# A change to a kernel

A Trainium2 kernel in raw Bass. Each change is traced through the code before it is run; then its result is given, and at the end why.

## The inputs

The reference program's inputs, by name, type and shape:

~~~text
x: float32 [6250, 256]
src: int32 [106250]
dst: int32 [106250]
edge_weight: float32 [106250]
L0_gnn_weight: float32 [256, 256]
L0_gnn_bias: float32 [256]
L1_gnn_W: float32 [256, 256]
L1_gnn_b: float32 [256]
L1_gnn_mag_w: float32 [1, 256]
L1_gnn_mag_b: float32 [1]
L1_gnn_attn_w: float32 [1, 512]
L2_gnn_W: float32 [256, 256]
L2_gnn_a: float32 [1, 512]
L3_gnn_w_neigh: float32 [256, 256]
L3_gnn_w_self: float32 [256, 256]
L3_gnn_b_self: float32 [256]
~~~

## The kernel

This version passes the check below. Parts that the changes do not touch are left out, as marked.

~~~python
from contextlib import ExitStack
import concourse.bass as bass
from concourse import mybir
P = 128
F32 = mybir.dt.float32
BF16 = mybir.dt.bfloat16
I32 = mybir.dt.int32
ALU = mybir.AluOpType
ACT = mybir.ActivationFunctionType
AX = mybir.AxisListType
N, D, E = 6250, 256, 106250
NB = -(-N // P)
TAIL = N - (NB - 1) * P
ET = -(-E // P)
EC = -(-ET // P)
W = D + 3
AUX, AUX2, AUX3 = D, D + 1, D + 2
RING = 16
HALF = RING // 2
S_REAL = ET + NB - 1
ITERS = -(-S_REAL // RING)
S = ITERS * RING
assert S - S_REAL <= 1
SH = S // 2
UN = 7
assert ITERS % 2 == 1
assert NB % UN == 0 and SH <= 512 and TAIL > 96
OUTER = NB // UN
ACC_BANKS = 4
SLOTS = 40
GR = 20
NG = S // GR
TURNS = S // SLOTS
BATCH = 5
HOTS = 10
CMP = 10
SUBS = GR // BATCH
OWN = 4
BIG = 2e30
LATE = 17
BY_DVE = 5
FINISH = {(4, 6): (0, 1), (5, 3): (2,), (5, 6): (3,), (6, 3): (4,), (6, 6): (5, 6)}
SQ_ACT = 37
CW = S + 4
assert S % SLOTS == 0 and SLOTS == 2 * GR
GR0 = 16
NG0 = S // GR0
SLOTS0 = 3 * GR0
B0 = GR0 // 2
HOTS0 = 8
assert S % GR0 == 0 and SLOTS0 * W <= NB * D and 4 * OWN <= SLOTS
FAR = 1 << 20
MIN_NORM, LN_EPS = 1e-15, 1e-5
CLIP = 0.99999988079071044921875
MAX_BALL = 1.0 - 1e-5
LAYERS = 4
def gnn_program(nc, x, src, dst, edge_weight, w0, bias0, w1, b1, mag_w, mag_b, attn_w, w2, a2,
                w_neigh, w_self, b_self, out):
    with ExitStack() as ctx:
        def sb(name, shape, dt=F32):
            return ctx.enter_context(nc.sbuf_tensor(name, shape, dt))
        sems = {}
        def sem(name):
            if name not in sems:
                sems[name] = ctx.enter_context(nc.semaphore(name))
            return sems[name]
        X = sb("X", [P, NB, D])
        H = sb("H", [P, NB, W])
        A = sb("A", [P, NB, W])
        G = sb("G", [P, RING, W])
# ... lines 71 to 82 left out
        iota_part = sb("iota_part", [P, 1])
        ident = sb("ident", [P, P])
        wT = {n: sb(n, [P, 2, w]) for n, w in (("w0T", D), ("w1T", W), ("w2T", D + 2), ("wnT", D), ("wsT", D))}
        zero_col = sb("zero_col", [P, 1])
# ... lines 87 to 104 left out
        table = nc.dram_tensor("table", [NB * P, W], F32, kind="Internal").ap()
        rows_dram = nc.dram_tensor("rows_dram", [S, P], BF16, kind="Internal").ap()
        cuts_dram = nc.dram_tensor("cuts_dram", [S, P + 1], BF16, kind="Internal").ap()
        links_dram = nc.dram_tensor("links_dram", [3, CW], BF16, kind="Internal").ap()
        own_dram = nc.dram_tensor("own_dram", [P, S], F32, kind="Internal").ap()
        x_dram = nc.dram_tensor("x_dram", [NB * P, D], F32, kind="Internal").ap()
        psum = ctx.enter_context(nc.psum_tensor("psum", [P, 8, 512], F32))
# ... lines 112 to 116 left out
        def col(name):
            if name not in ncol:
                ncol[name] = len(ncol)
                assert len(ncol) <= 36
            return cols[:, ncol[name], :]
        def colb(name, b):
            c = col(name)
            return c[:, bass.ds(b, 1)]
        a_flat = A[:, :, :].rearrange("p b w -> p (b w)")
        h_flat = H[:, :, :].rearrange("p b w -> p (b w)")
# ... lines 127 to 135 left out
        JW = D + GR0 // 2
# ... lines 137 to 142 left out
        RSW = NG * (P + 1)
# ... lines 144 to 160 left out
        def en(name):
            return e_flat[:, e_names.index(name) * GR0:(e_names.index(name) + 1) * GR0]
# ... lines 163 to 168 left out
        link_in = e_flat[0:1, 8 * GR + 2:9 * GR + 2]
        link_out = e_flat[0:1, 9 * GR + 2:10 * GR + 2]
        links = e_flat[0:GR, 10 * GR + 2:10 * GR + 4]
        fall = e_flat[0:1, 10 * GR + 4:10 * GR + 5]
        fade = e_flat[0:1, 10 * GR + 5:10 * GR + 6]
        same_g = e_flat[:, 10 * GR + 6:10 * GR + 8]
# ... lines 175 to 215 left out
        FULL = (ET - 1) // P
        WHOLE = ET - 1 - FULL * P
        REST = E - (ET - 1) * P
        def blocks_at(engine, first, n):
            return nc.values_load_multi_w_load_instructions(
                block_tab[0:1, bass.ds(first, n)], engines=(engine,), min_val=0, max_val=NB - 1,
                skip_runtime_bounds_check_because="set-up clamps the steps' blocks to NB - 1")[1]
        block = ctx.enter_context(nc.Block())
        def part(c):
            return range(c * UN, c * UN + UN)
        def part_of(t, c):
            return t[:, c * UN:c * UN + UN]
        def sweep(eng, chain, step, then=None):
            with eng.Fori(0, OUTER) as i:
                for k in range(UN):
                    ins = step(i * UN + k, k)
                ins.then_inc(chain.sem, 1)
            chain.n += OUTER
            eng.wait_ge(chain.sem, chain.n)
        class Chain:
            def __init__(self, eng, name):
                self.eng, self.sem, self.n, self.turn, self.each = eng, sem(name), 0, None, 0
            def __call__(self, ins):
                ins.then_inc(self.sem, 1)
                self.n += 1
                self.eng.wait_ge(self.sem, self.n if self.turn is None else self.turn * self.each + self.n)
            def loop_begin(self, i, each):
                self.turn, self.each, self.first = i, each, self.n
            def loop_end(self, turns):
                assert self.n - self.first == self.each, self.n - self.first
                self.n = self.first + turns * self.each
                self.turn = None
        def landed(eng, s):
            f = s // B0
            eng.wait_ge(sem(f"batch0_{f % (SLOTS0 // B0)}"), 16 * B0 * (f // (SLOTS0 // B0) + 1))
        def batch_in(eng, q, i, j, ahead=0):
            eng.wait_ge(sem(f"batch_in{j}"), i * (16 * BATCH) + 16 * BATCH * (q * TURNS + 1 + ahead))
        def blk(t, b, lo=0, hi=D):
            if isinstance(b, int):
                return t[:, b, lo:hi]
            return t[:, bass.ds(b, 1), lo:hi].rearrange("p b d -> p (b d)")
        @block.sync
        def _(sp):
            def rows_in(name, dram, t):
                sp.dma_start(t[:, 0:FULL, :], dram[0:FULL * P * P].rearrange("(c p e) -> p c e", c=FULL, p=P)).then_inc(sem("edges_in"), 16)
                sp.dma_start(t[0:WHOLE, FULL, :], dram[FULL * P * P:(ET - 1) * P].rearrange("(p e) -> p e", e=P)).then_inc(sem("edges_in"), 16)
                sp.dma_start(t[WHOLE:WHOLE + 1, FULL, 0:REST], dram[(ET - 1) * P:E].rearrange("(p e) -> p e", p=1)).then_inc(sem("edges_in"), 16)
# ... lines 263 to 286 left out
            def store_table(layer):
                sp.wait_ge(sem("rows_ready"), layer + 1)
                sp.dma_start(table.rearrange("(b p) w -> p b w", p=P), H[:, :, :]).then_inc(sem("table_stored"), 16)
            def store_part(c):
                sp.dma_start(table[c * UN * P:(c + 1) * UN * P, :].rearrange("(b p) w -> p b w", p=P),
                             H[:, c * UN:c * UN + UN, :]).then_inc(sem("table_stored"), 16)
# ... lines 293 to 300 left out
            def keep_x(q, c):
                sp.wait_ge(sem("x_new"), q * NB + c * UN + UN)
                sp.dma_start(x_dram[c * UN * P:(c + 1) * UN * P, :].rearrange("(b p) d -> p b d", p=P),
                             X[:, c * UN:c * UN + UN, :]).then_inc(sem("x_kept"), 16)
            def x_back(q):
                sp.wait_ge(sem("used"), SLOTS + (q + 2) * S)
                for c in range(OUTER):
                    sp.dma_start(X[:, c * UN:c * UN + UN, :], x_dram[c * UN * P:(c + 1) * UN * P, :].rearrange("(b p) d -> p b d", p=P)
                                 ).then_inc(sem(f"x_back{min(c, 1)}"), 16)
# ... lines 310 to 368 left out
        def _(pool):
            pool.iota(iota_i, [[1, S]], base=0, channel_multiplier=0).then_inc(sem("iotas"), 1)
            pool.iota(tno_i, [[P, EC]], base=0, channel_multiplier=1).then_inc(sem("iotas"), 1)
            pool.memset(ident[:, :], 0.0).then_inc(sem("ident_zero"), 1)
            pool.wait_ge(sem("ident_zero"), 1)
            pool.affine_select(out=ident[:, :], in_=ident[:, :], compare_op=ALU.not_equal, fill=1.0, base=0,
                               pattern=[[-1, P]], channel_multiplier=1).then_inc(sem("iotas"), 1)
            def gathers_layer0():
                for s in range(S):
                    if s % B0 == 0 and s >= SLOTS0:
                        pool.wait_ge(sem("used"), SLOTS + s + B0 - SLOTS0)
                    pool.indirect_dma_start(ring0[:, s % SLOTS0, :], None, table,
                                            bass.IndirectOffsetOnAxis(src_tab[:, s:s + 1], 0)
                                            ).then_inc(sem(f"batch0_{s // B0 % (SLOTS0 // B0)}"), 16)
            def gathers(q):
                pool.wait_ge(sem("x_kept"), 16 * OUTER * (q + 1))
                for s in range(S):
                    if s % BATCH == 0:
                        pool.wait_ge(sem("used"), (q + 1) * S + s + BATCH)
                    pool.indirect_dma_start(ring[:, s % SLOTS, :], None, table,
                                            bass.IndirectOffsetOnAxis(src_tab[:, s:s + 1], 0)
                                            ).then_inc(sem(f"batch_in{s // BATCH % (SLOTS // BATCH)}"), 16)
            pool.wait_ge(sem("steps_out"), 16 * (2 * EC + 2))
            pool.memset(A[:, :, :], 0.0).then_inc(sem("sums_zero"), 1)
# ... lines 393 to 398 left out
        def _(pe):
# ... lines 400 to 421 left out
            for h in range(2):
                ins = pe.matmul(psum[0:1, 2 + h, 0:SH], ident[:, P - 1:P], dst_tab[:, h * SH:h * SH + SH],
                                start=True, stop=True)
            ins.then_inc(sem("dst_turned"), 1)
            pe.wait_ge(sem("rows_kept"), 1)
            def turn(n, source, b):
                j = n * NB + b
                if n == 0:
                    pe.wait_ge(sem("v_ready"), 1)
                elif n < 3:
                    pe.wait_ge(sem("normed"), (n - 1) * NB + b + 1)
                else:
                    pe.wait_ge(sem("means"), b + 1)
                pe.wait_ge(sem("turned_kept"), j + 1)
                for c in range(2):
                    ins = pe.transpose(turned[j % 4][:, c * P:c * P + P], source[:, b, c * P:c * P + P], ident[:, :])
                ins.then_inc(sem("turned"), 1)
            def mult(n, weight, width, bias, b):
                j = n * NB + b
                pe.wait_ge(sem("turned_kept"), j + 5)
                pe.wait_ge(sem("product_kept"), j + 1)
                for c in range(2):
                    ins = pe.matmul(product[j % 4][:, 0:width], vT[:, j % UN, c * P:c * P + P], weight[:, c, :],
                                    start=(c == 0), stop=(c == 1 and bias is None))
                if bias is not None:
                    ins = pe.matmul(product[j % 4][:, 0:width], ones_row, bias, start=False, stop=True)
                ins.then_inc(sem("product"), 1)
            def transform(n, source, weight, width, bias=None):
                for b in range(NB + 1):
                    if b < NB:
                        turn(n, source, b)
                    if b:
                        mult(n, weight, width, bias, b - 1)
            def turn_late(b):
                pe.wait_ge(sem("late_kept"), b)
                for c in range(2):
                    ins = pe.transpose(late_turned[:, c * P:c * P + P], H[:, b, c * P:c * P + P], ident[:, :])
                ins.then_inc(sem("late_turned"), 1)
            def mult_late(b):
                pe.wait_ge(sem("late_kept"), b + 1)
                pe.wait_ge(sem("self_in"), b)
                for c in range(2):
                    pe.matmul(late_product, late_v[:, c * P:c * P + P], wT["wsT"][:, c, :], start=(c == 0), stop=False)
                pe.matmul(late_product, ones_row, bias_row["bs"], start=False, stop=True).then_inc(sem("late_product"), 1)
            def sum_step0(s):
                pe.wait_ge(sem("hot_w"), GR + s + 1)
                pe.wait_ge(sem("sum_added"), s + 1)
                pe.matmul(psum[:, s % ACC_BANKS, 0:W], hots0[:, s % HOTS0, :], ring0[:, s % SLOTS0, :],
                          start=True, stop=True).then_inc(sem("used"), 1)
            def sum_step(q, i, k):
                if q < 2:
                    pe.wait_ge(sem("hot_w"), i * SLOTS + ((q + 1) * S + GR + k + 1))
                elif k % BATCH == 0:
                    pe.wait_ge(sem("hot_1"), i * (SLOTS // BATCH) + (k // BATCH + 1))
                    batch_in(pe, q, i, k // BATCH)
                pe.wait_ge(sem("sum_added"), i * SLOTS + ((q + 1) * S + k + 1))
                pe.matmul(psum[:, k % ACC_BANKS, 0:W], hots[:, k % HOTS, :], ring[:, k, :],
                          start=True, stop=True).then_inc(sem("used"), 1)
            def own_row(s, at):
                if s % B0 == 0:
                    pe.wait_ge(sem("hot_f"), s // B0 + 1)
                if s >= 4:
                    pe.wait_ge(sem("own_used"), s - 3)
                pe.matmul(psum[:, 4 + s % 4, 0:D + 1], oht[:, s // B0 % 2, s % B0, :], blk(H, at, 0, D + 1),
                          start=True, stop=True).then_inc(sem("own_row"), 1)
            def sums_layer0():
                pe.wait_ge(sem("own_squares"), 1)
                for g in range(-2, NG0):
                    if g + 2 < NG0:
                        at = blocks_at(mybir.EngineType.PE, (g + 2) * GR0, GR0)
                    for k in range(GR0):
                        if g + 2 < NG0:
                            own_row((g + 2) * GR0 + k, at[k])
                        if g >= 0:
                            sum_step0(g * GR0 + k)
            def own_batch(q, i, h, m, first):
                vs = blocks_at(mybir.EngineType.PE, i * SLOTS + first * BATCH, BATCH)
                if m == 0:
                    pe.wait_ge(sem("own_taken"), i * 2 + (first // SUBS + 1))
                pe.wait_ge(sem("hot_t"), i * (2 * SUBS) + (first + 3))
                for k in range(BATCH):
                    c = m * BATCH + k
                    ins = pe.matmul(psum[:, 4 + h, c * OWN:c * OWN + P], hot_t[:, first % 2, k, :],
                                    u_parts[:, bass.ds(vs[k] * OWN, P)], start=True, stop=True)
                ins.then_inc(sem("own_done"), 1)
            def turn_scores(n):
                pe.wait_ge(sem("scores"), n)
                pe.transpose(psum[0:GR, 4, 0:P], cand, ident[:, :]).then_inc(sem("scores_t"), 1)
            def turn_ends(n):
                pe.wait_ge(sem("ends"), n)
                pe.sem_inc(sem("pe_go"), 1)
                pe.transpose(psum[0:1, 5, 0:GR], run_max[:, P - 1:P], ident[0:GR, 0:GR])
                pe.transpose(psum[0:1, 5, GR:2 * GR], back_max[:, 0:1], ident[0:GR, 0:GR]).then_inc(sem("ends_t"), 1)
            def turn_links(n):
                pe.wait_ge(sem("links"), n)
                pe.sem_inc(sem("pe_go"), 1)
                pe.transpose(psum[0:GR, 6, 0:1], link_in, ident[0:1, 0:1])
                pe.transpose(psum[0:GR, 6, 1:2], link_out, ident[0:1, 0:1]).then_inc(sem("links_t"), 1)
            def turn_maxima(n):
                pe.wait_ge(sem("maxima"), n)
                pe.sem_inc(sem("pe_go"), 1)
                pe.transpose(psum[:, 7, 0:GR], run_max, ident[0:GR, 0:GR]).then_inc(sem("maxima_t"), 1)
            def spread_fade(n):
                pe.wait_ge(sem("fade"), n)
                pe.sem_inc(sem("pe_go"), 1)
                pe.matmul(psum[:, 7, P:P + 1], ones0, fade, start=True, stop=True).then_inc(sem("fade_t"), 1)
            def softmax_sums():
                pe.wait_ge(sem("links_in"), 16 * 5)
                pe.wait_ge(sem("ones0"), 1)
                pe.matmul(psum[:, 7, 2 * P:2 * P + NG], ones0, dst_tab[0:1, 0:S:GR],
                          start=True, stop=True).then_inc(sem("first_dst"), 1)
                turn_scores(1)
                turn_ends(1)
                turn_links(1)
                turn_maxima(1)
                spread_fade(1)
                def turn(i, last):
                    for h in range(2):
                        on = not (last and h)
                        n = i * 2 + (h + 2)
                        for k in range(GR):
                            sum_step(0, i, h * GR + k)
                            if on and k == 8:
                                turn_scores(n)
                            if on and k == 10:
                                turn_ends(n)
                            if on and k == 12:
                                turn_links(n)
                            if on and k == 14:
                                turn_maxima(n)
                        if on:
                            spread_fade(n)
                for i in range(TURNS):
                    turn(i, i == TURNS - 1)
            def scored_sums():
# ... lines 557 to 559 left out
                def turn(i, last):
                    for h in range(2):
                        for k in range(GR):
                            sum_step(1, i, h * GR + k)
                            if not (last and h) and k in (4, 8, 12, 15):
                                m = (4, 8, 12, 15).index(k)
                                own_batch(1, i, 1 - h, m, SUBS + h * SUBS + m)
                for i in range(TURNS):
                    turn(i, i == TURNS - 1)
            def plain_sums():
                pe.wait_ge(sem("table_stored"), 16 + 16 * 3 * OUTER)
                for i in range(TURNS):
                    for k in range(SLOTS):
                        sum_step(2, i, k)
                        b, at = divmod(i * SLOTS + k, LATE)
                        if b < NB and at == 2:
                            turn_late(b)
                        if b < NB and at == 8:
                            mult_late(b)
            sums_layer0()
# ... lines 580 to 587 left out
        def _(act):
            chain = Chain(act, "act_step")
            def func(out_, in_, f, **kw):
                kw.setdefault("bias", zero_col[:, 0:1])
                return act.activation(out_, in_, f, **kw)
            act.sem_inc(sem("turned_kept"), 4)
            act.sem_inc(sem("coef_ready"), 2)
            act.wait_ge(sem("small_consts"), 1)
            def keep_turned(n, b):
                j = n * NB + b
                act.wait_ge(sem("turned"), j + 1)
                if j >= UN:
                    act.wait_ge(sem("product"), j - UN + 1)
                act.copy(vT[:, j % UN, :], turned[j % 4]).then_inc(sem("turned_kept"), 1)
            def weigh0(s):
                act.wait_ge(sem("equal_0"), s + 1)
                if s >= HOTS0:
                    act.wait_ge(sem("used"), SLOTS + s - HOTS0 + 1)
                func(hots0[:, s % HOTS0, :], equal0[:, s % GR0, :], ACT.Identity,
                     scale=coef[:, s // GR0 % 2, s % GR0:s % GR0 + 1]).then_inc(sem("hot_w"), 1)
            def own_hots(f):
                act.wait_ge(sem("hot_n"), f + 1)
                if f >= 2:
                    act.wait_ge(sem("own_row"), (f - 1) * B0)
                act.copy(oht[:, f % 2, :, :].rearrange("p k e -> p (k e)"),
                         hot_n[:, f % 2, :, :].rearrange("p k e -> p (k e)")).then_inc(sem("hot_f"), 1)
            def edge_roots(g):
                act.wait_ge(sem("sn2"), g + 1)
                func(en("sn"), en("sn2"), ACT.Sqrt).then_inc(sem("sn"), 1)
            def edge_logs(g):
                act.wait_ge(sem("sn_clipped"), g + 1)
                func(en("ln_p"), en("clip"), ACT.Ln, bias=tiny[:, 1:2])
                func(en("ln_m"), en("clip"), ACT.Ln, bias=tiny[:, 1:2], scale=-1.0).then_inc(sem("logs"), 1)
# ... lines 621 to 635 left out
            def group_coefs(q, i, h):
                act.wait_ge(sem("z_ready"), i * 2 + (q * NG + h + 1))
                func(cg[h % 2], zg[h % 2], ACT.Exp).then_inc(sem("coef_ready"), 1)
                if q == 0:
                    func(fade, fall, ACT.Exp, bias=zero_col[0:1, 0:1]).then_inc(sem("fade"), 1)
                act.wait_ge(sem("coef_ready"), i * 2 + (q * NG + h + 3))
            def weigh(q, i, t):
                if t % CMP == 0:
                    act.wait_ge(sem("equal_in"), i * (SLOTS // CMP) + (q * (S // CMP) + t // CMP + 1))
                act.wait_ge(sem("used"), i * SLOTS + (SLOTS + (q + 1) * S + t + 1 - HOTS))
                func(hots[:, t % HOTS, :], equal[:, t % GR, :], ACT.Identity,
                     scale=cg[t // GR][:, t % GR:t % GR + 1]).then_inc(sem("hot_w"), 1)
            def dst_rows_in(i, first):
                act.wait_ge(sem("hot_t"), i * (2 * SUBS) + (first + 1))
                act.sem_inc(sem("act_go"), 1)
                m = first % 2
                act.dma_start(dst_rows[:, m, :, :],
                              rows_dram[bass.ds(i * SLOTS + first * BATCH, BATCH), :].rearrange("(o k) e -> o k e", o=1)
                              .to_broadcast([P, BATCH, P])).then_inc(sem(f"dst_rows{m}"), 16)
            def weighted(q):
                if q == 1:
# ... lines 657 to 660 left out
                def turn(i, last):
                    for h in range(2):
                        for k in range(GR):
                            if q == 1 and k in (0, 3, 7, 11) and not (last and h):
                                dst_rows_in(i, SUBS + h * SUBS + (0, 3, 7, 11).index(k))
                            weigh(q, i, h * GR + k)
                        if not (last and h):
                            group_coefs(q, i, h + 1)
                for i in range(TURNS):
                    turn(i, i == TURNS - 1)
            def rstd(n):
                act.wait_ge(sem("var_ready"), n + 1)
                func(col("std"), mv[:, :, 1], ACT.Sqrt, bias=tiny[:, 0:1]).then_inc(sem("std_ready"), 1)
            def relu_norm(n):
                act.wait_ge(sem("rstd_ready"), n + 1)
                with act.Fori(0, OUTER) as i:
                    for k in range(UN):
                        b = i * UN + k
                        ins = func(blk(H, b), blk(X, b), ACT.Relu, bias=colb("nmr", b), scale=colb("rstd", b))
                    ins.then_inc(sem("h_ready"), 1)
                chain.eng.wait_ge(sem("h_ready"), OUTER * (n + 1))
            def square_sums(source, name, go, n, done):
                act.wait_ge(sem(go), n)
                with act.Fori(0, OUTER) as i:
                    for k in range(UN):
                        b = i * UN + k
                        if k == 0:
                            act.wait_ge(sem("sq_turn"), sq[0] * OUTER + i + 1)
                        ins = func(vT[:, k, :], blk(source, b), ACT.Square, accum_out=colb(name, b))
                    ins.then_inc(sem("sq_turn"), 1)
                sq[0] += 1
                act.wait_ge(sem("sq_turn"), sq[0] * OUTER + 1)
                act.sem_inc(sem(done), 1)
            def root_part(n, c):
                act.wait_ge(sem("var_part"), (n - 1) * OUTER + c + 1)
                func(part_of(col("std"), c), mv[:, c * UN:c * UN + UN, 1], ACT.Sqrt, bias=tiny[:, 0:1]).then_inc(sem("std_part"), 1)
            def norm_block(n, b):
                if b % UN == 0:
                    act.wait_ge(sem("rstd_part"), (n - 1) * OUTER + b // UN + 1)
                func(H[:, b, 0:D], X[:, b, :], ACT.Relu, bias=col("nmr")[:, b:b + 1],
                     scale=col("rstd")[:, b:b + 1]).then_inc(sem("normed"), 1)
            def square_block(source, name, b, m):
                if m >= 2:
                    act.wait_ge(sem("squared"), m - 1)
                func(square_out[:, m % 2, :], source, ACT.Square, accum_out=col(name)[:, b:b + 1]).then_inc(sem("squared"), 1)
            def norm_and_turn(n, squares=False):
                root_part(n, 0)
                for b in range(NB + 3):
                    if b < NB:
                        norm_block(n, b)
                    if 0 < b <= NB:
                        keep_turned(n, b - 1)
                    if squares and b > 2:
                        act.wait_ge(sem("product_kept"), n * NB + b + 2)
                        square_block(H[:, b - 3, 0:D], "mm", b - 3, b - 3)
                    if b < NB and b % UN == 3 and b // UN + 1 < OUTER:
                        root_part(n, b // UN + 1)
# ... lines 718 to 723 left out
            def node_func(n, out_, in_, f, **kw):
                act.wait_ge(sem("arg_ready"), n)
                func(out_, in_, f, **kw).then_inc(sem("value_ready"), 1)
            def node_logs(n, c):
                act.wait_ge(sem("arg_ready"), n)
                func(col("ln_p"), col(c), ACT.Ln, bias=tiny[:, 1:2])
                func(col("ln_m"), col(c), ACT.Ln, bias=tiny[:, 1:2], scale=-1.0).then_inc(sem("value_ready"), 1)
# ... lines 731 to 793 left out
        def _(dve):
# ... lines 795 to 810 left out
            dve.sem_inc(sem("hot_w"), GR)
# ... lines 812 to 886 left out
            def layernorm(n):
# ... lines 888 to 897 left out
                chain(dve.reciprocal(col("rstd"), col("std")))
                stt(col("nmr"), mv[:, :, 0], -1.0, col("rstd"), ALU.mult, ALU.mult).then_inc(sem("rstd_ready"), 1)
                dve.wait_ge(sem("h_ready"), OUTER * (n + 1))
            def compare(out_, first, n, numbers=None):
                numbers = iota_node[:, :] if numbers is None else numbers
                return tt(out_, numbers.rearrange("p (o n) -> p o n", o=1).to_broadcast([P, n, P]),
                          dst_tab[:, bass.ds(first, n)].rearrange("p (s o) -> p s o", o=1).to_broadcast([P, n, P]),
                          ALU.is_equal)
            def add_sum(q, i, t, at, same=None):
                dve.wait_ge(sem("sum_added"), i * SLOTS + (ACC_BANKS + (q + 1) * S + t))
                dve.wait_ge(sem("used"), i * SLOTS + (SLOTS + (q + 1) * S + t + 1))
                if same is None:
                    same = same_tab[:, bass.ds(i * SLOTS + t, 1)]
                total = blk(A, at, 0, W)
                stt(total, total, same, psum[:, t % ACC_BANKS, 0:W], ALU.mult, ALU.add).then_inc(sem("sum_added"), 1)
            def equals(q, i, t):
                dve.wait_ge(sem("hot_w"), i * SLOTS + ((q + 1) * S + t + CMP))
                compare(equal[:, t % GR:t % GR + CMP, :], i * SLOTS + t, CMP, iota_psum).then_inc(sem("equal_in"), 1)
            def ring_in(q, i, h):
                for j in range(SUBS):
                    batch_in(dve, q, i, h % 2 * SUBS + j, h // 2)
            def guard(out_, in_, least=MIN_NORM ** 2):
                chain(ts(out_, in_, least, None, ALU.max))
            calls = [0]
            def scalar_func(ins):
                ins.then_inc(sem("arg_ready"), 1)
                calls[0] += 1
                dve.wait_ge(sem("value_ready"), calls[0])
            sq = [0, 0]
            def ask_squares():
                dve.sem_inc(sem("sq_go"), 1)
            def got_squares():
                sq[1] += 1
                dve.wait_ge(sem("sq_done"), sq[1])
            def rows(source, k_scale, b):
                return ts(blk(source, b), blk(source, b), colb(k_scale, b), None, ALU.mult)
            dve.wait_ge(sem("x_in"), 32)
            layernorm(0)
# ... lines 936 to 951 left out
            def own_numbers(f):
                dve.wait_ge(sem(f"rows0_in{f % 2}"), 16 * (f // 2 + 1))
                if f >= 2:
                    dve.wait_ge(sem("hot_f"), f - 1)
                ts(hot_n[:, f % 2, :, :].rearrange("p k e -> p (k e)"), rows0[:, f % 2, :, :].rearrange("p k e -> p (k e)"),
                   iota_part[:, 0:1], None, ALU.is_equal).then_inc(sem("hot_n"), 1)
            def own_dot(s):
                k, q = s % GR0, s // GR0 % 2
                at = GR0 // 2 - 1 - k // 2
                dve.wait_ge(sem("own_row"), s + 1)
                if s % B0 == 0:
                    landed(dve, s)
                if s >= 2:
                    dve.wait_ge(sem("own_used"), s - 1)
                stt(junk0[:, q, k % 2, at:at + D + 1], psum[:, 4 + s % 4, 0:D + 1], 1.0, ring0[:, s % SLOTS0, 0:D + 1],
                    ALU.mult, ALU.mult, accum_out=en(f"dot{q}")[:, k:k + 1]).then_inc(sem("own_used"), 1)
            def equal_to(s):
                if s >= GR0:
                    dve.wait_ge(sem("hot_w"), GR + s - GR0 + 1)
                ts(equal0[:, s % GR0, :], iota_b[:, :], dst_tab[:, s:s + 1], None, ALU.is_equal).then_inc(sem("equal_0"), 1)
            def pairs(t):
                return t.rearrange("p (j m) -> p j m", m=2)
            def edge_distances(g):
                q, first = g % 2, g * GR0 % SLOTS0
                rows_ = ring0[:, first:first + GR0, :]
                y2 = rows_[:, :, AUX2]
                half = junk0[:, q, :, D:D + GR0 // 2][:, :, ::-1].rearrange("p m j -> p j m")
# ... lines 979 to 990 left out
            def edge_scales(g):
                dve.wait_ge(sem("sn"), g + 1)
                ts(en("clip"), en("sn"), CLIP, None, ALU.min).then_inc(sem("sn_clipped"), 1)
                chain(dve.reciprocal(en("r"), en("sn")))
                chain(stt(en("r"), en("r"), 0.5, en("inv"), ALU.mult, ALU.mult))
                chain(tt(en("scale"), en("r"), w_tab[:, g * GR0:(g + 1) * GR0], ALU.mult))
            def edge_coefs(g):
                dve.wait_ge(sem("logs"), g + 1)
                chain(tt(en("log"), en("ln_p"), en("ln_m"), ALU.subtract))
                tt(coef[:, g % 2, :], en("log"), en("scale"), ALU.mult).then_inc(sem("coefs"), 1)
            dve.wait_ge(sem("sums_zero"), 1)
            for g in range(-3, NG0):
                if g >= 0:
                    at = blocks_at(mybir.EngineType.DVE, g * GR0, GR0)
                for k in range(GR0):
                    if g >= 0:
                        add_sum(-1, 0, g * GR0 + k, at[k])
                    if 0 <= g + 2 < NG0:
                        own_dot((g + 2) * GR0 + k)
# ... lines 1010 to 1035 left out
            def dots(source, other, name):
                with dve.Fori(0, OUTER) as i:
                    for k in range(UN):
                        if k == 0:
                            dve.wait_ge(chain.sem, i + chain.n)
                        b = i * UN + k
                        ins = stt(junk[:, k, :], blk(source, b), 1.0, other(b), ALU.mult, ALU.mult,
                                  accum_out=colb(name, b))
                    ins.then_inc(chain.sem, 1)
                chain.n += OUTER
                dve.wait_ge(chain.sem, chain.n)
# ... lines 1047 to 1058 left out
            def mobius(x2, y2, xy):
                chain(stt(col("num1"), col(xy), 2.0, y2, ALU.mult, ALU.add))
                chain(ts(col("num1"), col("num1"), 1.0, None, ALU.add))
                chain(tt(col("t1"), col(x2), y2, ALU.mult))
                chain(stt(col("t1"), col(xy), 2.0, col("t1"), ALU.mult, ALU.add))
                chain(ts(col("t1"), col("t1"), 1.0, MIN_NORM, ALU.add, ALU.max))
                chain(dve.reciprocal(col("inv"), col("t1")))
# ... lines 1066 to 1074 left out
            def keep_product(n, b, out_):
                dve.wait_ge(sem("product"), n * NB + b + 1)
                return dve.tensor_copy(out_, product[(n * NB + b) % 4][:, 0:out_.shape[1]]).then_inc(sem("product_kept"), 1)
            for b in range(NB):
                keep_product(0, b, A[:, b, 0:D])
# ... lines 1080 to 1091 left out
            def artanh_of_norm():
                scalar_func(ts(col("f1"), col("f0"), CLIP, None, ALU.min))
                chain(tt(col("t3"), col("ln_p"), col("ln_m"), ALU.subtract))
                chain(ts(col("t3"), col("t3"), 0.5, None, ALU.mult))
# ... lines 1096 to 1131 left out
            def block_stats(n, b):
                dve.wait_ge(sem("x_new"), (n - 1) * NB + b + 1)
                dve.bn_stats(out=stats[:, b, 0:6], in_=X[:, b, :]).then_inc(sem("stats"), 1)
            def var_part(n, c):
                dve.wait_ge(sem("stats"), (n - 1) * NB + c * UN + UN)
                now = part_of(stats, c)
                m0, m1, v0, v1 = now[:, :, 1], now[:, :, 4], now[:, :, 2], now[:, :, 5]
                two, odd, off = part_of(col("msum"), c), part_of(col("vsum"), c), part_of(col("moff"), c)
                tt(off, m0, m1, ALU.subtract)
                tt(odd, v0, v1, ALU.add)
                chain(tt(two, m0, m1, ALU.add))
                chain(stt(off, off, 0.25, off, ALU.mult, ALU.mult))
                stt(mv[:, c * UN:c * UN + UN, 1], odd, 1.0 / D, off, ALU.mult, ALU.add).then_inc(sem("var_part"), 1)
            def finish_part(n, c):
                dve.wait_ge(sem("std_part"), (n - 1) * OUTER + c + 1)
                chain(dve.reciprocal(part_of(col("rstd"), c), part_of(col("std"), c)))
                stt(part_of(col("nmr"), c), part_of(col("msum"), c), -0.5, part_of(col("rstd"), c), ALU.mult,
                    ALU.mult).then_inc(sem("rstd_part"), 1)
# ... lines 1150 to 1165 left out
            def add_to_x(b):
                return stt(X[:, b, :], A[:, b, 0:D], col("t1")[:, b:b + 1], X[:, b, :], ALU.mult,
                           ALU.add).then_inc(sem("x_new"), 1)
            def best_scores(i, h):
                ring_in(0, i, h)
                at = ring[:, h % 2 * GR:h % 2 * GR + GR, :]
                chain(tt(tg, at[:, :, AUX3], not_own[:, bass.ds(i * SLOTS + h * GR, GR)], ALU.add))
                tt(cand, tg, at[:, :, AUX2], ALU.max).then_inc(sem("scores"), 1)
            def row_maxima(i, h):
                chain(dve.tensor_copy(cut, blk(cuts, i * 2 + h, 0, P + 1)))
                dve.wait_ge(sem("scores_t"), i * 2 + (h + 1))
                dve.tensor_tensor_scan(run_max, cut[:, 0:P], psum[0:GR, 4, 0:P], -BIG, ALU.add, ALU.max)
                dve.tensor_tensor_scan(back_max[:, ::-1], cut[:, 1:P + 1][:, ::-1], psum[0:GR, 4, 0:P][:, ::-1], -BIG,
                                       ALU.add, ALU.max).then_inc(sem("ends"), 1)
            def row_links(i, h):
                s0 = i * SLOTS + h * GR
                dve.wait_ge(sem("ends_t"), i * 2 + (h + 1))
                chain(dve.tensor_copy(run_row[:, 0:1], run_row[:, GR:GR + 1]))
                dve.tensor_tensor_scan(back_row[:, 0:GR][:, ::-1], no_back[:, bass.ds(s0, GR)],
                                       psum[0:1, 5, GR:2 * GR][:, ::-1], -BIG, ALU.add, ALU.max)
                chain(dve.tensor_tensor_scan(run_row[:, 1:GR + 1], no_pass[:, bass.ds(s0, GR)], psum[0:1, 5, 0:GR],
                                             run_row[:, 0:1], ALU.add, ALU.max))
                tt(link_in, run_row[:, 0:GR], no_link[:, bass.ds(s0, GR)], ALU.add)
                tt(link_out, back_row[:, 1:GR + 1], no_link[:, bass.ds(s0 + 1, GR)], ALU.add).then_inc(sem("links"), 1)
                dve.wait_ge(sem("links"), i * 2 + (h + 1))
                chain(tt(peak, link_in[:, 0:1], back_row[:, 0:1], ALU.max))
                ts(fall, run_row[:, 0:1], peak, 0.0, ALU.subtract, ALU.min)
            def group_maxima(i, h):
                dve.wait_ge(sem("links_t"), i * 2 + (h + 1))
                chain(dve.tensor_copy(links, psum[0:GR, 6, 0:2]))
                chain(dve.tensor_tensor_scan(back_max, cut[:, 0:P], psum[0:GR, 4, 0:P], links[:, 0:1], ALU.add, ALU.max))
                dve.tensor_tensor_scan(run_max[:, ::-1], cut[:, 1:P + 1][:, ::-1], back_max[:, ::-1], links[:, 1:2],
                                       ALU.add, ALU.max).then_inc(sem("maxima"), 1)
            def softmax_exponents(i, h):
                dve.wait_ge(sem("maxima_t"), i * 2 + (h + 1))
                dve.wait_ge(sem("coef_ready"), i * 2 + (h + 1))
                tt(zg[h % 2], ring[:, h % 2 * GR:h % 2 * GR + GR, AUX2], psum[:, 7, 0:GR],
                   ALU.subtract).then_inc(sem("z_ready"), 1)
            def fade_first(i, h):
                dve.wait_ge(sem("fade_t"), i * 2 + (h + 1))
                chain(stt(fade_1, psum[:, 7, P:P + 1], -1.0, is_first[:, bass.ds(i * 2 + h, 1)], ALU.add, ALU.mult))
                chain(ts(same_g[:, h:h + 1], fade_1, 1.0, same_tab[:, bass.ds(i * SLOTS + h * GR, 1)], ALU.add, ALU.mult))
            def softmax_sums():
                chain(dve.tensor_copy(iota_psum, iota_node[:, :]))
                dve.wait_ge(sem("links_in"), 16 * 5)
                equals(0, 0, 0)
                equals(0, 0, CMP)
                best_scores(0, 0)
                row_maxima(0, 0)
                row_links(0, 0)
                group_maxima(0, 0)
                softmax_exponents(0, 0)
                def turn(i, last):
                    for h in range(2):
                        at = blocks_at(mybir.EngineType.DVE, i * SLOTS + h * GR, GR)
                        fade_first(i, h)
                        for k in range(GR):
                            add_sum(0, i, h * GR + k, at[k], same_g[:, h:h + 1] if k == 0 else None)
                            if last and h:
                                continue
                            if k == 3:
                                equals(0, i, (h + 1) * GR)
                            if k == 6:
                                best_scores(i, h + 1)
                            if k == 8:
                                row_maxima(i, h + 1)
                            if k == 10:
                                row_links(i, h + 1)
                            if k == 12:
                                group_maxima(i, h + 1)
                            if k == 14:
                                softmax_exponents(i, h + 1)
                            if k == 17:
                                equals(0, i, (h + 1) * GR + CMP)
                for i in range(TURNS):
                    turn(i, i == TURNS - 1)
            def split_u():
                dve.memset(u_parts, 0.0)
                parts = u_parts.rearrange("p (b c) -> p c b", c=OWN)[:, :, 0:NB]
                chain(dve.tensor_copy(col("t0"), col("u")))
                for c in range(3):
                    chain(dve.tensor_copy(parts[:, c, :], col("t0")))
                    if c < 2:
                        chain(tt(col("t0"), col("t0"), parts[:, c, :], ALU.subtract))
                dve.sem_inc(sem("u_parts"), 1)
            def turned_hots(i, first):
                dve.wait_ge(sem(f"dst_rows{first % 2}"), i * (16 * SUBS) + 16 * (first // 2 + 1))
                dve.wait_ge(sem("own_done"), i * (2 * SUBS) + (first + 1))
                ts(hot_t[:, first % 2, :, :].rearrange("p k e -> p (k e)"),
                   dst_rows[:, first % 2, :, :].rearrange("p k e -> p (k e)"), iota_part[:, 0:1], None,
                   ALU.is_equal).then_inc(sem("hot_t"), 1)
            def leaky_exponents(i, h):
                ring_in(1, i, h)
                dve.wait_ge(sem("own_done"), i * (2 * SUBS) + (2 + SUBS * (h + 1)))
                dve.tensor_reduce(tg, psum[:, 4 + h % 2, 0:GR * OWN].rearrange("p (k c) -> p k c", c=OWN)[:, :, 0:3], AX.X,
                                  ALU.add).then_inc(sem("own_taken"), 1)
                dve.wait_ge(sem("own_taken"), i * 2 + (h + 3))
                chain(tt(tg, tg, ring[:, h % 2 * GR:h % 2 * GR + GR, AUX2], ALU.add))
                chain(ts(cand, tg, -0.2, None, ALU.mult))
                dve.wait_ge(sem("coef_ready"), i * 2 + (NG + h + 1))
                stt(zg[h % 2], tg, -1.0, cand, ALU.mult, ALU.min).then_inc(sem("z_ready"), 1)
            def scored_sums():
                chain(dve.tensor_copy(iota_psum, iota_node[:, :]))
                for first in range(SUBS):
                    turned_hots(0, first)
                equals(1, 0, 0)
                equals(1, 0, CMP)
                leaky_exponents(0, 0)
                def turn(i, last):
                    for h in range(2):
                        at = blocks_at(mybir.EngineType.DVE, i * SLOTS + h * GR, GR)
                        for k in range(GR):
                            add_sum(1, i, h * GR + k, at[k])
                            if last and h:
                                continue
                            if k in (0, 4, 8, 12):
                                turned_hots(i, SUBS + h * SUBS + k // 4)
                            if k == 2:
                                equals(1, i, (h + 1) * GR)
                            if k == 15:
                                leaky_exponents(i, h + 1)
                            if k == 17:
                                equals(1, i, (h + 1) * GR + CMP)
                for i in range(TURNS):
                    turn(i, i == TURNS - 1)
            def plain_sums():
                def ones(i, j):
                    dve.wait_ge(sem("used"), i * SLOTS + (SLOTS + 3 * S + (j - 1) * BATCH))
                    compare(hots[:, j % 2 * BATCH:j % 2 * BATCH + BATCH, :], i * SLOTS + j * BATCH,
                            BATCH, iota_psum).then_inc(sem("hot_1"), 1)
                chain(dve.tensor_copy(iota_psum, iota_node[:, :]))
                ones(0, 0)
                def turn(i, last):
                    for t in range(SLOTS):
                        if t % GR == 0:
                            at = blocks_at(mybir.EngineType.DVE, i * SLOTS + t, GR)
                        if t % BATCH == 0 and not (last and t == SLOTS - BATCH):
                            ones(i, t // BATCH + 1)
                        add_sum(2, i, t, at[t % GR])
                        b, late = divmod(i * SLOTS + t, LATE)
                        if b < NB and late == 14:
                            dve.wait_ge(sem("late_product"), b + 1)
                            dve.wait_ge(sem(f"x_again{b // UN % 2}"), 16 * (b // UN // 2 + 1))
                            tt(H[:, b, 0:D], late_product, x_again[b // UN % 2][:, b % UN, :], ALU.add).then_inc(sem("self_in"), 1)
                for i in range(TURNS):
                    turn(i, i == TURNS - 1)
            dve.wait_ge(sem("x_in"), 64)
            norm_pipe(1, add_to_x, lambda b: keep_product(1, b, H[:, b, :]), None)
            dve.wait_ge(sem("product_kept"), 4 + 2 * NB)
            dve.wait_ge(sem("squared"), NB)
            scalar_func(ts(col("f0"), col("mm"), 1e-24, None, ALU.max))
            chain(dve.reciprocal(col("t1"), col("f0")))
            chain(stt(col("t1"), col("mag"), 1.5, col("t1"), ALU.mult, ALU.mult))
            dve.sem_inc(sem("scale_ready"), 1)
# ... lines 1320 to 1362 left out
            def add_to_x2(b):
                dve.wait_ge(sem("x_back1" if b >= UN else "x_back0"), 16 * (OUTER - 1) if b >= UN else 16)
                add_to_x(b)
            def scores_in(c):
                dve.wait_ge(sem("product_kept"), 4 + 2 * NB + c * UN + UN)
                chain(dve.tensor_copy(part_of(col("u"), c), H[:, c * UN:c * UN + UN, AUX]))
                dve.memset(H[:, c * UN:c * UN + UN, AUX], 1.0).then_inc(sem("scores_in"), 1)
# ... lines 1370 to 1379 left out
            def weighed(b):
                dve.wait_ge(sem("elu_in"), b + 1)
                ts(A[:, b, 0:D], A[:, b, 0:D], 0.0, col("t0")[:, b:b + 1], ALU.max, ALU.mult).then_inc(sem("weighed"), 1)
            def elu(b):
                dve.wait_ge(sem("elu_exp"), b + 1)
                dve.wait_ge(sem("weighed"), b + 1)
                stt(A[:, b, 0:D], H[:, b, 0:D], -1.0, A[:, b, 0:D], ALU.add, ALU.add).then_inc(sem("elu"), 1)
            def add_elu(b):
                dve.wait_ge(sem("x_back1" if b >= UN else "x_back0"), 2 * 16 * (OUTER - 1) if b >= UN else 32)
                dve.wait_ge(sem("elu"), b + 1)
                tt(X[:, b, :], X[:, b, :], A[:, b, 0:D], ALU.add).then_inc(sem("x_new"), 1)
# ... lines 1391 to 1416 left out
_INS = ["x", "src", "dst", "edge_weight", "L0_gnn_weight", "L0_gnn_bias", "L1_gnn_W", "L1_gnn_b", "L1_gnn_mag_w",
        "L1_gnn_mag_b", "L1_gnn_attn_w", "L2_gnn_W", "L2_gnn_a", "L3_gnn_w_neigh", "L3_gnn_w_self", "L3_gnn_b_self"]
def kernel(**inputs):
# ... lines 1420 to 1424 left out
    for name in _INS:
        a = _np.ascontiguousarray(inputs[name])
        arrays[f"in_{name}"] = a
        args.append(nc.dram_tensor(f"in_{name}", a.shape, mybir.dt.from_np(a.dtype), kind="ExternalInput").ap())
    args.append(nc.dram_tensor("out_0", (N, D), F32, kind="ExternalOutput").ap())
# ... lines 1430 to 1432 left out
~~~

## The check

Each version is built for the chip and then run in the instruction-level simulator with its race detector on. The run must end, and the outputs must be finite and agree with the reference within bounds. A version can fail by a data race, a semaphore race, a deadlock, NaN or inf, wrong values, a read of memory that it has not written, or a refusal by the build. The simulator fills memory that was never written with NaN and refuses most reads of bytes that still belong to an earlier tile. The race detector takes semaphore waits and drains, with what follows from them, as order. Queue order serves between TensorE's matmuls and transposes, except in the row-tile case below; on another engine it does not order a compute instruction's write after an earlier compute instruction's read, whatever the distance. It also counts as data races, when nothing orders them, two engines on one PSUM bank and 32-partition quadrant, reads included; two matmuls from different row tiles of one tiling mode into one bank and quadrant; and two Pool instructions in which different Q7 cores both read or both write the same 16 partitions, the cores being counted from each operand's start partition. A wait on an engine's compute instruction covers its earlier compute instructions. Most reads of SBUF or PSUM bytes last written under another tensor's name are refused, padding included.

## Change 1, to the kernel above

~~~diff
--- before.py
+++ after.py
@@ -33,7 +33,7 @@
 TURNS = S // SLOTS
 BATCH = 5
 HOTS = 10
-CMP = 10
+CMP = 5
 SUBS = GR // BATCH
 OWN = 4
 BIG = 2e30
@@ -910,6 +910,9 @@
                     same = same_tab[:, bass.ds(i * SLOTS + t, 1)]
                 total = blk(A, at, 0, W)
                 stt(total, total, same, psum[:, t % ACC_BANKS, 0:W], ALU.mult, ALU.add).then_inc(sem("sum_added"), 1)
+            def next_blocks(i, t):
+                first = i * SLOTS + t
+                return blocks_at(mybir.EngineType.DVE, first, BATCH) if first < S else None
             def equals(q, i, t):
                 dve.wait_ge(sem("hot_w"), i * SLOTS + ((q + 1) * S + t + CMP))
                 compare(equal[:, t % GR:t % GR + CMP, :], i * SLOTS + t, CMP, iota_psum).then_inc(sem("equal_in"), 1)
@@ -1208,23 +1211,26 @@
             def softmax_sums():
                 chain(dve.tensor_copy(iota_psum, iota_node[:, :]))
                 dve.wait_ge(sem("links_in"), 16 * 5)
-                equals(0, 0, 0)
-                equals(0, 0, CMP)
+                for t in range(0, GR, CMP):
+                    equals(0, 0, t)
                 best_scores(0, 0)
                 row_maxima(0, 0)
                 row_links(0, 0)
                 group_maxima(0, 0)
                 softmax_exponents(0, 0)
+                at = next_blocks(0, 0)
                 def turn(i, last):
+                    nonlocal at
                     for h in range(2):
-                        at = blocks_at(mybir.EngineType.DVE, i * SLOTS + h * GR, GR)
                         fade_first(i, h)
                         for k in range(GR):
-                            add_sum(0, i, h * GR + k, at[k], same_g[:, h:h + 1] if k == 0 else None)
+                            add_sum(0, i, h * GR + k, at[k % BATCH], same_g[:, h:h + 1] if k == 0 else None)
+                            if k % BATCH == BATCH - 1:
+                                at = next_blocks(i, h * GR + k + 1)
                             if last and h:
                                 continue
-                            if k == 3:
-                                equals(0, i, (h + 1) * GR)
+                            if k in (1, 5, 11, 16):
+                                equals(0, i, (h + 1) * GR + (1, 5, 11, 16).index(k) * CMP)
                             if k == 6:
                                 best_scores(i, h + 1)
                             if k == 8:
@@ -1235,8 +1241,6 @@
                                 group_maxima(i, h + 1)
                             if k == 14:
                                 softmax_exponents(i, h + 1)
-                            if k == 17:
-                                equals(0, i, (h + 1) * GR + CMP)
                 for i in range(TURNS):
                     turn(i, i == TURNS - 1)
             def split_u():
@@ -1268,24 +1272,25 @@
                 chain(dve.tensor_copy(iota_psum, iota_node[:, :]))
                 for first in range(SUBS):
                     turned_hots(0, first)
-                equals(1, 0, 0)
-                equals(1, 0, CMP)
+                for t in range(0, GR, CMP):
+                    equals(1, 0, t)
                 leaky_exponents(0, 0)
+                at = next_blocks(0, 0)
                 def turn(i, last):
+                    nonlocal at
                     for h in range(2):
-                        at = blocks_at(mybir.EngineType.DVE, i * SLOTS + h * GR, GR)
                         for k in range(GR):
-                            add_sum(1, i, h * GR + k, at[k])
+                            add_sum(1, i, h * GR + k, at[k % BATCH])
+                            if k % BATCH == BATCH - 1:
+                                at = next_blocks(i, h * GR + k + 1)
                             if last and h:
                                 continue
                             if k in (0, 4, 8, 12):
                                 turned_hots(i, SUBS + h * SUBS + k // 4)
-                            if k == 2:
-                                equals(1, i, (h + 1) * GR)
+                            if k in (2, 6, 10, 17):
+                                equals(1, i, (h + 1) * GR + (2, 6, 10, 17).index(k) * CMP)
                             if k == 15:
                                 leaky_exponents(i, h + 1)
-                            if k == 17:
-                                equals(1, i, (h + 1) * GR + CMP)
                 for i in range(TURNS):
                     turn(i, i == TURNS - 1)
             def plain_sums():
@@ -1295,13 +1300,15 @@
                             BATCH, iota_psum).then_inc(sem("hot_1"), 1)
                 chain(dve.tensor_copy(iota_psum, iota_node[:, :]))
                 ones(0, 0)
+                at = next_blocks(0, 0)
                 def turn(i, last):
+                    nonlocal at
                     for t in range(SLOTS):
-                        if t % GR == 0:
-                            at = blocks_at(mybir.EngineType.DVE, i * SLOTS + t, GR)
                         if t % BATCH == 0 and not (last and t == SLOTS - BATCH):
                             ones(i, t // BATCH + 1)
-                        add_sum(2, i, t, at[t % GR])
+                        add_sum(2, i, t, at[t % BATCH])
+                        if t % BATCH == BATCH - 1:
+                            at = next_blocks(i, t + 1)
                         b, late = divmod(i * SLOTS + t, LATE)
                         if b < NB and late == 14:
                             dve.wait_ge(sem("late_product"), b + 1)
~~~

### Trace

1. Hunks in order.
- `CMP = 10` becomes 5. It feeds `equals` (sem `hot_w`, slice of `equal`, `equal_in`) and `weigh` (`equal_in` thresholds).
- `next_blocks` is new: it loads 5 block numbers on the DVE through `blocks_at`, or gives None when `first >= S`.
- DVE `softmax_sums`: four opening `equals`, `at` carried with `nonlocal` and indexed `k % BATCH`. In the loop, `equals` moves from k = 3, 17 to k = 1, 5, 11, 16.
- DVE `scored_sums`: the same, with `equals` moved from k = 2, 17 to k = 2, 6, 10, 17.
- DVE `plain_sums`: only the block loading changes.

2. Constants. NB = 49, ET = 831, S_REAL = 879, ITERS = 55, S = 880, TURNS = 22, NG = 44, SUBS = 4, GR/CMP = 4, SLOTS/CMP = 8, S/CMP = 176.

3. Do the `equal_in` counts still match? `weigh` waits for `i * 8 + (q * 176 + t // 5 + 1)` at t = 0, 5, .... The DVE gives 4 before the loop and 4 in each of 43 half turns: 176 per q. First trip: t = 0 needs 1. Middle trip: i = 10, t = 25 needs 80 + 6 = 86, and the DVE's block for step 425 is number 85 counted from 0, hence 86. Last: i = 21, t = 35 needs 168 + 8 = 176. The q = 1 round starts at 177. These agree.

4. Is `equal` overwritten too early? `equals` waits `hot_w` at `i * SLOTS + ((q + 1) * S + t + CMP)`. `hot_w` starts at GR = 20 and layer 0 adds 880. For q = 0, i = 0, t = 20 the wait is 905, which is 5 weighed steps, 0..4; the block overwrites slots 0..4. At t = 35 it is 920, steps 0..19, and slots 15..19 are written. Opening blocks wait 885 to 900, already covered by layer 0's total of 900. The reuse wait is exact.

5. Can the moved waits deadlock in q = 0? At k = 1 the DVE needs weighed step 4, and `weigh` needs `used` only for step t - 10. At k = 5 it needs step 9, with no `used` from this half. At k = 11 it needs step 14, so sum step 4. At k = 16 it needs step 19, so sum step 9. `add_sum` has already waited for sum steps 11 and 16. The ACT runs `group_coefs` only between halves, and its `z_ready` came at k = 14 of the previous half. No cycle.

6. The same for q = 1. At k = 6 weighed step 9 is needed; the ACT first issues `dst_rows_in` at its k = 7 only afterwards. At k = 10 weighed step 14 is needed, which passes `dst_rows_in` at k = 11 with first = 7 and a wait for `hot_t` 8. `hot_t` evidently starts at 2 (first = 0 asks for 1, first = 1 for 2), so 8 means `turned_hots(5)`, issued at DVE k = 4. At k = 17 all four are issued. No cycle.

7. Block numbers. `next_blocks(0, 0)` loads steps 0..4; after k = 4 it loads 5..9; after h = 0, k = 19 it loads `first` = 20; after turn 0, t = 39 it loads 40. At the end `first` = 880 gives None and no step follows. The reload sits before `continue`, so the last half gets it as well. `at` is bound in the enclosing function before `turn` runs. Right.

8. `compare` also reads `iota_psum`. Do the new positions let that read meet a PE write in its bank? `psum` is `[P, 8, 512]`, all 8 banks, and the line that places `iota_psum` is left out. The copy and the broadcast to `[P, n, P]` show that it spans all partitions. The name and the fresh copy before each phase say PSUM, so its bank can be narrowed from passing positions.

9. Banks 0..3: `sum_step` writes `psum[:, k % ACC_BANKS, 0:W]` throughout, up to four steps ahead of the DVE, so a read there at k = 3 or 17 would have met it. Bank 7: the old `equals` at k = 17 followed `softmax_exponents` at k = 14. `spread_fade` writes `psum[:, 7, P:P + 1]` after sum step 19, which requires only the addition of step 15; `fade_t` is waited for only in the next `fade_first`. That would already have been unordered. Bank 7 is excluded.

10. Banks 4 and 5, from q = 1: `own_batch(1, i, 1 - h, 0, ...)` writes bank 5 - h after sum step 4. It needs `turned_hots` from DVE k = 0 and `sum_added` for step 0. The DVE's `equals` at k = 2 has no wait on `own_done` after that write and could overlap it, in bank 5 for h = 0 and bank 4 for h = 1. Both are excluded. Bank 6 remains: in q = 1 no printed PE line writes it, and in q = 0 only `turn_links` does.

11. Now the q = 0 handshake on bank 6. `row_links` at DVE k = 10 raises `links` with `.then_inc(sem("links"), 1)`. The PE, after sum step 12, does `pe.wait_ge(sem("links"), n)` and writes `psum[0:GR, 6, 0:1]` and `1:2`. The DVE waits `links_t` in `group_maxima` at k = 12. Before, the reads at k = 3 were covered by the `links` increment, and those at k = 17 came after `links_t`. The window from k = 10 to k = 12 held no `equals`.

12. The change puts `equals(0, i, (h + 1) * GR + 10)` at k = 11, inside the window. For i = 0, h = 0, n = 2: the DVE raises `links` to 2 at k = 10 and runs `add_sum` 11, waiting for sum step 11. It then waits `hot_w` 880 + 30 + 5 = 915 (steps 0..14 weighed) and reads `iota_psum`. Does any of this order it against `turn_links(2)`? `weigh` 14 depends on sum step 4; `add_sum` 11 on sum step 11; both precede the transposes. In the other direction, sum step 12 needs only the addition of step 8, and `links` was raised before the read. Neither direction closes.

13. The transposes write partitions 0..19 and the compare reads all 128, so they share quadrant 0. The Trainium skill's PSUM page says that two engines on one bank and quadrant collide even at disjoint columns. Column separation does not help.

14. The other moved reads: k = 1 and 5 precede `best_scores` at k = 6 and stand outside the links window; k = 16 follows `links_t`, and its open fade window concerns bank 7. In q = 1 the reads at 6 and 10 use bank 6, which `own_batch` leaves alone. `equal` slices stay guarded as in step 4.

15. Weighing. Counts, block loads and progress hold. The fault is the `equals` at k = 11 in `softmax_sums`, between `links` and `links_t`, against `turn_links` in bank 6, met already in the first half turn. The remaining doubt is that the placement of `iota_psum` is inferred rather than printed. The forecast is a PSUM bank conflict between VectorE and TensorE, reported as a data race.

Verdict before the run: it fails with a data race (chance of passing: 17 in 100).

### Result

The version failed with a data race.

~~~text
PsumBankConflict: PSUM bank conflict (core 0): DVE READ(psum) and the earlier PE WRITE(psum) both use PSUM bank 6, partitions 0-31, and nothing orders them: the earlier instruction is PE instruction #2308 and engine DVE is only synchronized with PE instructions through #2305.
Prior Instruction I-24267 :  PE Matmult out=[dt.float32@psum_set+3073:[[4096, 20], [1, 1]]] in=[dt.float32@ident_set:[[128, 1], [1, 1]], dt.float32@ecols_set+182:[[288, 1], [1, 20]]] start_tensor_calc=True stop_tensor_calc=True is_transpose=True tile_size=(32, 32) tile_position=(0, 0)  update:S[links_t]++1
Current Instruction I-72412 : DVE TensorTensor wait:S[hot_w]>=915 out=[dt.bfloat16@G_set+6956:[[8288, 128], [1, 640]]] in=[dt.float32@psum_set+3200:[[4096, 128], [0, 5], [1, 128]], dt.float32@dst_tab_set+30:[[880, 128], [1, 5], [0, 128]]] op=AluOpType.is_equal  update:S[equal_in]++1
~~~

## Trying a fix

Step 12 found this: the wait `hot_w` 915 belongs to the DVE `equals` at k = 11, and the PE transpose into bank 6 with `links_t` to `turn_links`. At k = 13 the read follows the `links_t` wait of `group_maxima`, plainly outside the window.

~~~diff
--- before.py
+++ after.py
@@ -1230,6 +1230,6 @@
                             if last and h:
                                 continue
-                            if k in (1, 5, 11, 16):
-                                equals(0, i, (h + 1) * GR + (1, 5, 11, 16).index(k) * CMP)
+                            if k in (1, 5, 13, 16):
+                                equals(0, i, (h + 1) * GR + (1, 5, 13, 16).index(k) * CMP)
                             if k == 6:
                                 best_scores(i, h + 1)
~~~

At k = 13 the wait for `links_t` at k = 12 orders the compare after both transposes, and the next `links` increment comes after it. The order and number of blocks stay, so 915 and the `equal_in` counts hold. Weighed step 14 needs sum step 4 only, so no cycle appears. In the scored round `own_batch` writes banks 4 and 5, leaving bank 6 free. Left-out lines are the small remaining risk. Chance of passing: 92 in 100.

The patched version passed the check.

The run confirms that k = 13 closes the conflict in the simulator; the patched version was not run on a chip. It cures the fault with no new wait and keeps the blocks of 5; one compare of each half turn comes two additions later. By the printed code k = 10 would also serve, since the `equals` stands before `row_links` there; that was not run. "needs sum step 4 only" holds among sum steps: `weigh` also waits for `equal_in`.

## Why change 1 failed

The deciding rule, in the message and on the Trainium skill's PSUM page, is that two engines may not use one bank and quadrant at once, even at different columns. Before the change every compare stood outside the span from the `links` increment to the `links_t` wait, so those two semaphores ordered it. A run on a chip would be harmed when the accesses overlap: the page says colliding reads mostly return wrong data and the run ends with an error. Chip behaviour here: not run.

The trace in hindsight. The forecast was right. Steps 11 and 12 decided it, and the patched version, which moves that one compare out of the window, passed. Step 6 is false in "the ACT first issues `dst_rows_in` at its k = 7 only afterwards": weighed step 9 comes after that call, made before step 7 is weighed. The call has first = 6 in the first half and waits for `hot_t` 7, which `turned_hots(4)` at DVE k = 0 supplies, so no cycle follows. Step 6 also inferred the start value of `hot_t`. Steps 8 to 10 inferred bank 6 for `iota_psum`, whose placement is left out, by excluding the other banks; the message's offset 3200 settles that doubt.

To carry over. When a PSUM access is moved on one engine, list every access of another engine to the same bank and quadrant, reads included, and check that waits or drains, or what follows from them, still order each pair. Here that means the new position must not fall between the semaphore that releases the TensorE write and the wait for its completion. Disjoint columns do not separate the two.
